# A change to a kernel

A Trainium2 kernel in raw Bass. Each change is traced through the code before it is run; then its result is given, and at the end why.

## The inputs

From the reference program:

~~~python
kernel_name = 'mk_adj_preln_d1_adj_512_a08dc8'
_drawn_inputs = setup_inputs
def setup_inputs(seed: int = 0):
    np.random.seed(seed)
    _w = jnp.asarray
    def _rec_inputs():
        import jax
        import jax.numpy as jnp
        _gk = jax.random.key(seed)
        x = -0.0002928 + 1 * jax.random.normal(jax.random.fold_in(_gk, 1), (8, 2048, 512), jnp.float32)
        _a = jax.random.bernoulli(jax.random.fold_in(_gk, 2), 0.00195312, (8, 2048, 2048))
        _a = jnp.logical_or(_a, jnp.swapaxes(_a, -1, -2))
        _a = jnp.logical_or(_a, jnp.eye(2048, dtype=bool))
        adj = _a.astype(jnp.int32)
        return x, adj
    x, adj = _rec_inputs()
    def _L0_gnn_setup():
        import jax, jax.numpy as jnp
        import numpy as np
        NEG_SLOPE = 0.2
        key = jax.random.key(seed)
        k1, k2, k3, k4, k5 = jax.random.split(key, 5)
        B, N, H = (8, 1024, 512)
        node_features = jax.random.normal(k1, (B, N, H), dtype=jnp.float32)
        adjacency_matrix = jax.random.randint(k2, (B, N, N), 0, 2, dtype=jnp.int32)
        scale = 1.0 / np.sqrt(2 * H)
        attn_w_src = jax.random.uniform(k3, (H,), jnp.float32, -scale, scale)
        attn_w_dst = jax.random.uniform(k4, (H,), jnp.float32, -scale, scale)
        attn_b = jax.random.uniform(k5, (1,), jnp.float32, -scale, scale)
        return {'node_features': node_features, 'adjacency_matrix': adjacency_matrix, 'attn_w_src': attn_w_src, 'attn_w_dst': attn_w_dst, 'attn_b': attn_b}
    _L0_gnn_all = _L0_gnn_setup()
    _L0_gnn_in = {k: v for k, v in _L0_gnn_all.items() if k in ('attn_w_src', 'attn_w_dst', 'attn_b', )}
    del _L0_gnn_all
    return {
        "x": x,
        "adj": adj,
        "L0_gnn_attn_w_src": _L0_gnn_in["attn_w_src"],
        "L0_gnn_attn_w_dst": _L0_gnn_in["attn_w_dst"],
        "L0_gnn_attn_b": _L0_gnn_in["attn_b"],
    }
def setup_inputs(seed=0):
    import zlib
    import numpy as np
    out = dict(_drawn_inputs(seed))
    spreads = {}
    factors = {}
    for name, (base, spread) in spreads.items():
        noise = np.random.default_rng([zlib.crc32(name.encode()), seed]).standard_normal(out[name].shape)
        drawn = base * np.exp(spread * noise) if base else spread * noise
        out[name] = jnp.asarray(drawn.astype(out[name].dtype))
    for name, factor in factors.items():
        out[name] = (out[name] * factor).astype(out[name].dtype)
    return out
~~~

## The kernel

This version passes the check below. Parts that the changes do not touch are left out, as marked.

~~~python
from contextlib import ExitStack
import concourse.bass as bass
from concourse import mybir
F32 = mybir.dt.float32
F16 = mybir.dt.float16
BF16 = mybir.dt.bfloat16
I32 = mybir.dt.int32
ALU = mybir.AluOpType
ACT = mybir.ActivationFunctionType
AX = mybir.AxisListType
P = 128
SLOPE = 0.2
STEEP = 1.0 - SLOPE
EPS = 1e-5
P_SCALE = 4096.0
H_SCALE = 512.0
TINY = 2.0 ** -60
ROW_SCALE = 2.0 ** -65
LOWEST = -3.0e38
class Batch:
    def __init__(self, index, units, tiles, quarters, rows, slot, first=False):
        self.index, self.units, self.tiles, self.quarters, self.rows = index, units, tiles, quarters, rows
        self.slot = slot
        self.first = first
def gnn_layer(nc, x, adj, w_src, w_dst, attn_b, out):
    B, N, H = x.shape
    T = N // P
    WIDE = 4
    Q = T // WIDE
    I = WIDE * P
    STEPS = Q * T
    MAIN = 460
    REST = H - MAIN
    HC = H + 2
    AHEAD = 2
# ... lines 36 to 38 left out
    row_scratch = nc.dram_tensor("row_scratch", [B, 2 * T * P], F32, kind="Internal").ap()
    NORM_STEP = [1 + 3 * t for t in range(T)]
    ROWS_STEP = NORM_STEP[-1] + 4
    GATE_STEP = [[q * T + s for s in ((2, 5, 8, 11) if q < Q - 1 else (6, 8, 9, 11))] for q in range(Q)]
    nc.disable_value_cache = True
    with ExitStack() as ctx:
        def sb(name, shape, dt):
            return ctx.enter_context(nc.sbuf_tensor(name, shape, dt))
        def ps(name, shape, dt):
            return ctx.enter_context(nc.psum_tensor(name, shape, dt))
        def sem(name):
            return ctx.enter_context(nc.semaphore(name))
        adj_int = sb("adj_int", [P, 2, N], I32)
        mask = sb("mask", [P, 2, WIDE, N], BF16)
        gate_diag = sb("gate_diag", [P, 2, WIDE, P], BF16)
        h_hi = sb("h_hi", [P, 2, T, HC], F16)
        h_lo = sb("h_lo", [P, 2, T, HC], F16)
        x_norm = sb("x_norm", [P, 4, H], F32)
        x_res = sb("x_res", [P, WIDE, H], F32)
        out_sb = sb("out_sb", [P, WIDE, H], F32)
        h_full = sb("h_full", [P, 2, H], F32)
        prod = sb("prod", [P, 2, H], F32)
# ... lines 61 to 68 left out
        w_src_b = sb("w_src_b", [P, H], F32)
        w_dst_b = sb("w_dst_b", [P, H], F32)
# ... lines 71 to 73 left out
        ident_b = sb("ident_b", [P, P], BF16)
# ... lines 75 to 99 left out
        gate = sb("gate", [P, WIDE], F32)
        rest_sb = sb("rest_sb", [P, WIDE, REST + 1], F32)
        inv_sum = sb("inv_sum", [P, WIDE], F32)
        acc = ps("acc", [P, WIDE, 512], F32)
# ... lines 104 to 106 left out
        weights_loaded = sem("weights_loaded")
        adj_loaded = [sem(f"adj_loaded{i}") for i in range(2)]
        x_norm_loaded = [sem(f"x_norm_loaded{i}") for i in range(4)]
        x_res_loaded = [sem(f"x_res_loaded{i}") for i in range(WIDE)]
        stored = [sem(f"stored{i}") for i in range(WIDE)]
# ... lines 112 to 123 left out
        h_full_ready = sem("h_full_ready")
        h_hi_ready = sem("h_hi_ready")
        h_lo_ready = sem("h_lo_ready")
        prod_ready = sem("prod_ready")
        dot_ready = sem("dot_ready")
# ... lines 129 to 144 left out
        gate_ready = sem("gate_ready")
        gate_diag_ready = sem("gate_diag_ready")
        mask_turned = sem("mask_turned")
        score_ready = sem("score_ready")
        prob_ready = sem("prob_ready")
        prob_hi_ready = sem("prob_hi_ready")
        prob_lo_ready = sem("prob_lo_ready")
        unit_done = sem("unit_done")
        acc_ready = sem("acc_ready")
        inv_ready = sem("inv_ready")
        acc_read = sem("acc_read")
        rest_ready = sem("rest_ready")
        rest_read = sem("rest_read")
        def known_below(n, limit):
            return isinstance(n, int) and n < limit
        def batch_at(n):
            return Batch(n, STEPS * n, T * n, Q * n, N * n, n % 2, n == 0)
        def over_batches(eng, body):
            with eng.Fori(0, B // 2 - 1) as pair:
                held = [eng.snap(pair * (2 * c)) for c in (1, STEPS, T, Q, N)]
                b0, b1, b2 = (Batch(*(h + c * k for h, c in zip(held, (1, STEPS, T, Q, N))), k % 2)
                              for k in range(3))
                body(b0, b1)
                body(b1, b2)
            body(batch_at(B - 2), batch_at(B - 1))
            body(batch_at(B - 1), None)
        first = batch_at(0)
        block = ctx.enter_context(nc.Block())
        @block.sync
        def _(sp):
            def load_x_norm(nb, t):
                if nb.first:
                    if t >= 4:
                        sp.wait_ge(h_full_ready, t - 3)
                else:
                    sp.wait_ge(h_full_ready, nb.tiles + t - 3)
                sp.dma_start(x_norm[:, t % 4, :], x_rows[bass.ds(nb.rows + P * t, P), :]) \
                    .then_inc(x_norm_loaded[t % 4], 16)
            def load_adj(nb, q, k):
                if nb.first and q == 0:
                    if k >= 2:
                        sp.wait_ge(mask_ready, k - 1)
                else:
                    sp.wait_ge(mask_ready, nb.tiles + WIDE * q + k - 1)
                sp.dma_start(adj_int[:, k % 2, :], adj_rows[bass.ds(nb.rows + I * q + P * k, P), :]) \
                    .then_inc(adj_loaded[k % 2], 16)
            def load_x_res(b, q):
                for w in range(WIDE):
                    if not (b.first and q == 0):
                        sp.wait_ge(acc_read, b.tiles + WIDE * q + w + 1)
                    sp.dma_start(x_res[:, w, :], x_rows[bass.ds(b.rows + I * q + P * w, P), :]) \
                        .then_inc(x_res_loaded[w], 16)
            def store(b, q):
                for w in range(WIDE):
                    sp.wait_ge(acc_read, b.tiles + WIDE * (q + 1) + w + 1)
                    sp.dma_start(out_rows[bass.ds(b.rows + I * q + P * w, P), :], out_sb[:, w, :]) \
                        .then_inc(stored[w], 16)
            def write_rows(nb):
                sp.wait_ge(rows_ready, nb.index + 1)
                sp.dma_start(row_scratch[bass.ds(nb.index, 1), :].rearrange("a (r p) -> (a r) p", p=P), rows_sb[:, :]) \
                    .then_inc(rows_written, 16)
            def load_d_row(nb):
                sp.wait_ge(d_top_ready, nb.tiles)
                sp.wait_ge(rows_written, 16 * (nb.index + 1))
                sp.dma_start(d_row[:, :], row_scratch[bass.ds(nb.index, 1), 0:N].partition_broadcast(P)) \
                    .then_inc(d_row_loaded, 16)
            def load_s_row(b, q):
                if not (b.first and q == 0):
                    sp.wait_ge(score_ready, b.units + T * (q - 1) + 1)
                sp.wait_ge(rows_written, 16 * (b.index + 1))
                sp.dma_start(s_row[:, q % 2, :],
                             row_scratch[bass.ds(b.index, 1), N + I * q:N + I * (q + 1)].partition_broadcast(P)) \
                    .then_inc(s_row_loaded[q % 2], 16)
            sp.dma_start(w_src_b[:, :], w_src.rearrange("(a h) -> a h", a=1).partition_broadcast(P)) \
                .then_inc(weights_loaded, 16)
            sp.dma_start(w_dst_b[:, :], w_dst.rearrange("(a h) -> a h", a=1).partition_broadcast(P)) \
                .then_inc(weights_loaded, 16)
            sp.dma_start(bias_b[:, :], attn_b.rearrange("(a h) -> a h", a=1).partition_broadcast(P)) \
                .then_inc(weights_loaded, 16)
# ... lines 224 to 263 left out
        def _(pool):
# ... lines 265 to 267 left out
            pool.wait_ge(const_step, 2)
            nc.gpsimd.memset(row_mul[0:T, :], ROW_SCALE).then_inc(consts_ready, 1)
            nc.gpsimd.affine_select(out=ident_f[:, :], in_=ident_f[:, :], compare_op=ALU.not_equal, fill=1.0,
                                    base=0, pattern=[[-1, P]], channel_multiplier=1).then_inc(const_step, 1)
            pool.wait_ge(const_step, 3)
            nc.gpsimd.tensor_copy(ident_b[:, :], ident_f[:, :]).then_inc(consts_ready, 1)
            nc.gpsimd.tensor_copy(ident_i[:, :], ident_f[:, :]).then_inc(consts_ready, 1)
            nc.gpsimd.memset(h_hi[:, :, :, H:HC], H_SCALE).then_inc(consts_ready, 1)
            pool.wait_ge(weights_loaded, 48)
            pool.nop(nofuse=True)
            nc.gpsimd.tensor_scalar(bias_steep[:, :], bias_b[:, :], STEEP, None, ALU.mult).then_inc(bias_scaled, 1)
            pool.wait_ge(bias_scaled, 1)
            nc.gpsimd.tensor_copy(row_add[:, :], bias_steep[0:2 * T, :]).then_inc(bias_scaled, 1)
            pool.wait_ge(bias_scaled, 2)
            nc.gpsimd.memset(row_add[0:T, :], 0.0).then_inc(consts_ready, 1)
            pool.wait_ge(consts_ready, 6)
            def norm_scalars(nb, t):
                n = nb.tiles + t
                pool.wait_ge(stats_ready, n + 1)
                pool.nop(nofuse=True)
                nc.gpsimd.tensor_scalar(var_eps[:, :], mean_var[:, t % 2, 1:2], EPS, H_SCALE ** -2,
                                        ALU.add, ALU.mult).then_inc(var_ready, 1)
                pool.wait_ge(var_ready, n + 1)
                nc.gpsimd.tensor_tensor(rstd[:, t % 2:t % 2 + 1], var_eps[:, :], minus_half[:, :],
                                        ALU.pow).then_inc(rstd_ready, 1)
                pool.wait_ge(rstd_ready, n + 1)
                nc.gpsimd.tensor_tensor(mean_rstd[:, :], mean_var[:, t % 2, 0:1], rstd[:, t % 2:t % 2 + 1],
                                        ALU.mult).then_inc(mean_rstd_ready, 1)
                pool.wait_ge(mean_rstd_ready, n + 1)
                pool.nop(nofuse=True)
                nc.gpsimd.tensor_scalar(shift[:, t % 2:t % 2 + 1], mean_rstd[:, :], -1.0, None,
                                        ALU.mult).then_inc(shift_ready, 1)
            def norm_products(nb, t):
                n = nb.tiles + t
                pool.wait_ge(h_full_ready, n + 1)
                for v, w in enumerate((w_dst_b, w_src_b)):
                    if not known_below(n, 1):
                        pool.wait_ge(dot_ready, 2 * n - 1 + v)
                    nc.gpsimd.tensor_tensor(prod[:, v, :], h_full[:, t % 2, :], w[:, :],
                                            ALU.mult).then_inc(prod_ready, 1)
                pool.wait_ge(h_hi_ready, n + 1)
                nc.gpsimd.tensor_tensor(h_lo[:, nb.slot, t, 0:H], h_full[:, t % 2, :],
                                        h_hi[:, nb.slot, t, 0:H], ALU.subtract).then_inc(h_lo_ready, 1)
            def batch_scalars(nb):
                pool.wait_ge(d_min_ready, nb.index + 1)
                pool.nop(nofuse=True)
                nc.gpsimd.tensor_scalar(lift_raw[:, :], d_min[:, :], -SLOPE / ROW_SCALE, 1.0,
                                        ALU.mult, ALU.add).then_inc(lift_raw_ready, 1)
                if not nb.first:
                    pool.wait_ge(gate_ready, nb.quarters)
                    pool.wait_ge(exp_bias_ready, nb.index)
                pool.wait_ge(lift_raw_ready, nb.index + 1)
                pool.nop(nofuse=True)
                nc.gpsimd.tensor_scalar(lift[:, :], lift_raw[:, :], 1.0, None, ALU.max).then_inc(lift_ready, 1)
                pool.wait_ge(dot_ready, 2 * nb.tiles + 2 * T)
                pool.nop(nofuse=True)
                nc.gpsimd.tensor_scalar(s_steep[:, :], dots[:, T:2 * T], STEEP, bias_steep[:, 0:1],
                                        ALU.mult, ALU.add).then_inc(s_steep_ready, 1)
            def fix_adj(nb, q, k):
                t = WIDE * q + k
                pool.wait_ge(adj_loaded[k % 2], 8 * nb.tiles + 16 * (t // 2 + 1))
                nc.gpsimd.tensor_tensor(adj_int[:, k % 2, t * P:(t + 1) * P], adj_int[:, k % 2, t * P:(t + 1) * P],
                                        ident_i[:, :], ALU.add).then_inc(adj_fixed, 1)
            def gates(nb, q):
                g = nb.quarters + q
                pool.wait_ge(d_top_ready, WIDE * (g + 1))
                pool.nop(nofuse=True)
                nc.gpsimd.tensor_scalar(d_max[:, :], d_top[:, :], TINY, 1.0 / ROW_SCALE,
                                        ALU.add, ALU.mult).then_inc(d_max_ready, 1)
                pool.wait_ge(d_max_ready, g + 1)
                pool.wait_ge(s_steep_ready, nb.index + 1)
                pool.nop(nofuse=True)
                nc.gpsimd.tensor_scalar(w_low[:, :], d_max[:, :], SLOPE, None, ALU.mult).then_inc(w_parts_ready, 1)
                nc.gpsimd.tensor_scalar(w_high[:, :], d_max[:, :], STEEP, None, ALU.mult).then_inc(w_parts_ready, 1)
                pool.wait_ge(w_parts_ready, 2 * (g + 1))
                nc.gpsimd.tensor_tensor(w_sum[:, :], w_high[:, :], s_steep[:, WIDE * q:WIDE * (q + 1)],
                                        ALU.add).then_inc(w_sum_ready, 1)
                pool.wait_ge(w_sum_ready, g + 1)
                pool.nop(nofuse=True)
                nc.gpsimd.tensor_scalar(w_pos[:, :], w_sum[:, :], 0.0, None, ALU.max).then_inc(w_pos_ready, 1)
                pool.wait_ge(w_pos_ready, g + 1)
                nc.gpsimd.tensor_tensor(w_max[:, :], w_low[:, :], w_pos[:, :], ALU.add).then_inc(w_max_ready, 1)
                pool.wait_ge(w_max_ready, g + 1)
                pool.wait_ge(lift_ready, nb.index + 1)
                pool.nop(nofuse=True)
                nc.gpsimd.tensor_scalar(gate[:, :], w_max[:, :], lift[:, 0:1], -1.0 / TINY,
                                        ALU.add, ALU.mult).then_inc(gate_ready, 1)
                pool.wait_ge(gate_ready, g + 1)
                if not known_below(g, 2):
                    pool.wait_ge(mask_turned, T * (g - 1) + 1)
                pool.nop(nofuse=True)
                for k in range(WIDE):
                    nc.gpsimd.tensor_scalar(gate_diag[:, q % 2, k, :], ident_b[:, :], gate[:, k:k + 1], None,
                                            ALU.mult).then_inc(gate_diag_ready, 1)
            for t in range(T):
                norm_scalars(first, t)
                norm_products(first, t)
            batch_scalars(first)
            for k in range(WIDE):
                fix_adj(first, 0, k)
            gates(first, 0)
            def steps(b, after):
                for s in range(STEPS):
                    q = s // T
                    nq, nb = (q + 1, b) if q < Q - 1 else (0, after)
                    if after:
                        for t in range(T):
                            if s == NORM_STEP[t]:
                                norm_scalars(after, t)
                            if s == NORM_STEP[t] + 1:
                                norm_products(after, t)
                        if s == ROWS_STEP + 3:
                            batch_scalars(after)
                    if nq > 0 or after:
                        for k in range(WIDE):
                            if s == GATE_STEP[q][k] - 1:
                                fix_adj(nb, nq, k)
                        if s == GATE_STEP[q][-1]:
                            gates(nb, nq)
            over_batches(pool, steps)
        @block.scalar
        def _(act):
            def normalise(nb, t):
                n = nb.tiles + t
                act.wait_ge(x_norm_loaded[t % 4], 4 * nb.tiles + 16 * (t // 4 + 1))
                act.wait_ge(shift_ready, n + 1)
                if not known_below(n, 2):
                    act.wait_ge(h_lo_ready, n - 1)
                nc.scalar.activation(h_full[:, t % 2, :], x_norm[:, t % 4, :], ACT.Relu,
                                     bias=shift[:, t % 2:t % 2 + 1],
                                     scale=rstd[:, t % 2:t % 2 + 1]).then_inc(h_full_ready, 1)
                act.wait_ge(h_full_ready, n + 1)
                if not nb.first:
                    act.wait_ge(unit_done, nb.units - STEPS + 1)
                nc.scalar.activation(h_hi[:, nb.slot, t, 0:H], h_full[:, t % 2, :],
                                     ACT.Copy).then_inc(h_hi_ready, 1)
            def sum_products(nb, t):
                n = nb.tiles + t
                for v in range(2):
                    act.wait_ge(prod_ready, 2 * n + v + 1)
                    if t == 0 and v == 0 and not nb.first:
                        act.wait_ge(rows_turned, nb.index)
                        act.wait_ge(s_steep_ready, nb.index)
                        act.wait_ge(d_steep_ready, nb.index)
                        act.wait_ge(exp_bias_ready, nb.index)
                    nc.scalar.activation(prod_junk[:, v, :], prod[:, v, :], ACT.Copy, scale=1.0 / H_SCALE,
                                         accum_out=dots[:, v * T + t:v * T + t + 1]).then_inc(dot_ready, 1)
            def set_exp_bias(nb):
                if not nb.first:
                    act.wait_ge(prob_ready, nb.units)
                act.wait_ge(lift_ready, nb.index + 1)
                act.wait_ge(dot_ready, 2 * nb.tiles + 2 * T)
                nc.scalar.activation(exp_bias[:, :], dots[:, 0:T], ACT.Identity,
                                     bias=lift[:, 0:1]).then_inc(exp_bias_ready, 1)
            def probabilities(b, s):
                u = b.units + s
                j = s % T
                act.wait_ge(score_ready, u + 1)
                if s == 0:
                    act.wait_ge(exp_bias_ready, b.index + 1)
                if not known_below(u, 2):
                    act.wait_ge(prob_lo_ready, u - 1)
                nc.scalar.activation(prob[:, s % 2, :], score[:, s % 2, :], ACT.Exp,
                                     bias=exp_bias[:, j:j + 1]).then_inc(prob_ready, 1)
                act.wait_ge(prob_ready, u + 1)
                nc.scalar.activation(prob_hi[:, s % 4, :], prob[:, s % 2, :], ACT.Copy,
                                     scale=P_SCALE).then_inc(prob_hi_ready, 1)
            for t in range(T):
                normalise(first, t)
                sum_products(first, t)
            set_exp_bias(first)
            for s in range(AHEAD):
                probabilities(first, s)
# ... lines 441 to 450 left out
                                normalise(after, t)
                            if s == NORM_STEP[t] + 2:
                                sum_products(after, t)
            over_batches(act, steps)
        @block.vector
        def _(dve):
            def norm_stats(nb, t):
                n = nb.tiles + t
                dve.wait_ge(x_norm_loaded[t % 4], 4 * nb.tiles + 16 * (t // 4 + 1))
                nc.vector.bn_stats(stats[:, t % 2, :], x_norm[:, t % 4, :]).then_inc(stats_raw, 1)
                dve.wait_ge(stats_raw, n + 1)
                if not known_below(n, 2):
                    dve.wait_ge(shift_ready, n - 1)
                dve.nop(nofuse=True)
                nc.vector.bn_aggr(mean_var[:, t % 2, :], stats[:, t % 2, :]).then_inc(stats_ready, 1)
            def take_rows(nb):
                dve.wait_ge(consts_ready, 6)
                dve.wait_ge(rows_turned, nb.index + 1)
                if not nb.first:
                    dve.wait_ge(rows_written, 16 * nb.index)
                nc.vector.tensor_scalar(rows_sb[:, :], rows_ps[0:2 * T, 0:P], row_mul[:, 0:1], row_add[:, 0:1],
                                        ALU.mult, ALU.add).then_inc(rows_ready, 1)
            def take_d_min(nb):
                dve.wait_ge(d_row_loaded, 16 * (nb.index + 1))
                if not nb.first:
                    dve.wait_ge(lift_raw_ready, nb.index)
                nc.vector.tensor_reduce(d_min[:, :], d_row[:, :], AX.X, ALU.min).then_inc(d_min_ready, 1)
            def mask_and_max(nb, q, k):
                t = WIDE * q + k
                n = nb.tiles + t
                g = nb.quarters + q
                dve.wait_ge(adj_fixed, n + 1)
                if not known_below(g, 2):
                    dve.wait_ge(mask_turned, T * (g - 1) + 1)
                nc.vector.tensor_scalar(mask[:, q % 2, k, :], adj_int[:, k % 2, :], 0.0, TINY,
                                        ALU.is_equal, ALU.max).then_inc(mask_ready, 1)
                dve.wait_ge(mask_ready, n + 1)
                dve.wait_ge(d_row_loaded, 16 * (nb.index + 1))
                if not known_below(g, 1):
                    dve.wait_ge(d_max_ready, g)
                if not known_below(n, 1):
                    dve.wait_ge(d_top_ready, n)
                dve.nop(nofuse=True)
                nc.vector.tensor_tensor_reduce(max_junk[:, :], d_row[:, :], mask[:, q % 2, k, :], 1.0, LOWEST,
                                               ALU.subtract, ALU.max, d_top[:, k:k + 1]).then_inc(d_top_ready, 1)
            def set_d_steep(nb):
                if not nb.first:
                    dve.wait_ge(score_ready, nb.units)
                dve.wait_ge(dot_ready, 2 * nb.tiles + 2 * T)
                nc.vector.tensor_scalar(d_steep[:, :], dots[:, 0:T], -STEEP, None,
                                        ALU.mult).then_inc(d_steep_ready, 1)
            def scores(b, s):
                u = b.units + s
                q, j = s // T, s % T
                if s == 0:
                    dve.wait_ge(d_steep_ready, b.index + 1)
                if j == 0:
                    dve.wait_ge(s_row_loaded[q % 2], 8 * b.quarters + 16 * (q // 2 + 1))
                dve.wait_ge(mask_turned, u + 1)
                if not known_below(u, 2):
                    dve.wait_ge(prob_ready, u - 1)
                nc.vector.scalar_tensor_tensor(score[:, s % 2, :], s_row[:, q % 2, :], d_steep[:, j:j + 1],
                                               gate_ps[s % 2][:, 0:I], ALU.max, ALU.add).then_inc(score_ready, 1)
            def low_halves(b, s):
                u = b.units + s
                dve.wait_ge(prob_hi_ready, u + 1)
                nc.vector.scalar_tensor_tensor(prob_lo[:, s % 4, :], prob[:, s % 2, :], P_SCALE,
                                               prob_hi[:, s % 4, :], ALU.mult,
                                               ALU.subtract).then_inc(prob_lo_ready, 1)
            def take_rest(b, q):
                g = b.quarters + q
                dve.wait_ge(rest_ready, g + 1)
                dve.wait_ge(acc_read, WIDE * g + WIDE)
                nc.vector.tensor_copy(rest_sb[:, :, :], acc_rest[:, 0:WIDE * (REST + 1)]
                                      .rearrange("p (w c) -> p w c", w=WIDE)).then_inc(rest_read, 1)
                dve.wait_ge(rest_read, g + 2)
                nc.vector.reciprocal(inv_sum[:, :], rest_sb[:, :, REST]).then_inc(inv_ready, 1)
            def finish(b, q, w):
                if w < WIDE - 1:
                    dve.wait_ge(acc_ready, (WIDE - 1) * b.quarters + (WIDE - 1) * q + w + 1)
                else:
                    dve.wait_ge(unit_done, b.units + T * (q + 1))
                if w == 0:
                    dve.wait_ge(inv_ready, b.quarters + q + 1)
                dve.wait_ge(x_res_loaded[w], 16 * b.quarters + 16 * (q + 1))
                dve.wait_ge(stored[w], 16 * b.quarters + 16 * (q + 1))
                nc.vector.scalar_tensor_tensor(out_sb[:, w, MAIN:H], rest_sb[:, w, 0:REST], inv_sum[:, w:w + 1],
                                               x_res[:, w, MAIN:H], ALU.mult, ALU.add)
                nc.vector.scalar_tensor_tensor(out_sb[:, w, 0:MAIN], acc[:, w, 0:MAIN], inv_sum[:, w:w + 1],
                                               x_res[:, w, 0:MAIN], ALU.mult, ALU.add).then_inc(acc_read, 1)
            dve.sem_inc(acc_read, WIDE)
            dve.sem_inc(rest_read, 1)
            for w in range(WIDE):
                dve.sem_inc(stored[w], 16)
            for t in range(T):
                norm_stats(first, t)
            take_rows(first)
            set_d_steep(first)
            take_d_min(first)
            for k in range(WIDE):
                mask_and_max(first, 0, k)
            scores(first, 0)
            scores(first, 1)
            low_halves(first, 0)
            def steps(b, after):
                for s in range(STEPS):
                    q = s // T
                    nq, nb = (q + 1, b) if q < Q - 1 else (0, after)
                    a = s + AHEAD
                    if s % T == 0 and q > 0:
                        finish(b, q - 1, WIDE - 1)
                    if a == STEPS and after:
                        set_d_steep(after)
                    if a < STEPS or after:
                        scores(b if a < STEPS else after, a % STEPS)
                    if a - 1 < STEPS or after:
                        low_halves(b if a - 1 < STEPS else after, (a - 1) % STEPS)
                    if after:
                        for t in range(T):
# ... lines 570 to 576 left out
                        for k in range(WIDE):
                            if s == GATE_STEP[q][k]:
                                mask_and_max(nb, nq, k)
                    if s % T == T - 1:
                        take_rest(b, q)
                        for w in range(WIDE - 1):
                            finish(b, q, w)
                finish(b, Q - 1, WIDE - 1)
            over_batches(dve, steps)
        @block.tensor
        def _(pe):
            def turn_rows(nb):
                pe.wait_ge(dot_ready, 2 * nb.tiles + 2 * T)
                if not nb.first:
                    pe.wait_ge(rows_ready, nb.index)
                nc.tensor.transpose(rows_ps[0:2 * T, 0:P], dots[:, :], ident_f[:, :]).then_inc(rows_turned, 1)
            def turn_masks(b, s):
                u = b.units + s
                q, j = s // T, s % T
                if j == 0:
                    pe.wait_ge(gate_diag_ready, b.tiles + WIDE * (q + 1))
                    pe.wait_ge(mask_ready, b.tiles + WIDE * (q + 1))
                if not known_below(u, 2):
                    pe.wait_ge(score_ready, u - 1)
                for k in range(WIDE):
                    last = nc.tensor.matmul(gate_ps[s % 2][:, k * P:(k + 1) * P],
                                            mask[:, q % 2, k, j * P:(j + 1) * P], gate_diag[:, q % 2, k, :],
                                            start=True, stop=True)
                last.then_inc(mask_turned, 1)
            def multiply(b, s):
                u = b.units + s
                q, j = s // T, s % T
                if s == 0:
                    pe.wait_ge(h_lo_ready, b.tiles + T)
                pe.wait_ge(prob_hi_ready, u + 1)
                pe.wait_ge(prob_lo_ready, u + 1)
                hi = h_hi[:, b.slot, j, :]
                lo = h_lo[:, b.slot, j, :]
                start, stop = j == 0, j == T - 1
                if start:
                    pe.wait_ge(rest_read, b.quarters + q + 1)
                for w in range(WIDE):
                    p_hi = prob_hi[:, s % 4, w * P:(w + 1) * P]
                    p_lo = prob_lo[:, s % 4, w * P:(w + 1) * P]
                    c = w * (REST + 1)
                    rest = acc_rest[:, c:c + REST + 1]
                    nc.tensor.matmul(rest, p_hi, hi[:, MAIN:H + 1], start=start and w == 0, stop=False,
                                     skip_group_check=True)
                    nc.tensor.matmul(acc_rest[:, c:c + REST], p_hi, lo[:, MAIN:H], start=False, stop=False,
                                     skip_group_check=True)
                    last = nc.tensor.matmul(rest, p_lo, hi[:, MAIN:H + 1], start=False, stop=stop,
                                            skip_group_check=True)
                if stop:
                    last.then_inc(rest_ready, 1)
                for w in range(WIDE):
                    if start:
                        pe.wait_ge(acc_read, b.tiles + WIDE * q + w + 1)
                    p_hi = prob_hi[:, s % 4, w * P:(w + 1) * P]
                    p_lo = prob_lo[:, s % 4, w * P:(w + 1) * P]
                    main = acc[:, w, 0:MAIN]
                    nc.tensor.matmul(main, p_hi, hi[:, 0:MAIN], start=start, stop=False)
                    nc.tensor.matmul(main, p_hi, lo[:, 0:MAIN], start=False, stop=False)
                    last = nc.tensor.matmul(main, p_lo, hi[:, 0:MAIN], start=False, stop=stop)
                    if stop and w < WIDE - 1:
                        last.then_inc(acc_ready, 1)
                last.then_inc(unit_done, 1)
            pe.wait_ge(consts_ready, 6)
            turn_rows(first)
            turn_masks(first, 0)
            turn_masks(first, 1)
            def steps(b, after):
                for s in range(STEPS):
                    a = s + AHEAD
                    if s == ROWS_STEP and after:
                        turn_rows(after)
                    if a < STEPS or after:
                        turn_masks(b if a < STEPS else after, a % STEPS)
                    multiply(b, s)
            over_batches(pe, steps)
_INS = ["x", "adj", "L0_gnn_attn_w_src", "L0_gnn_attn_w_dst", "L0_gnn_attn_b"]
def kernel(**inputs):
# ... lines 658 to 663 left out
    for name in _INS:
        a = _np.ascontiguousarray(inputs[name])
        arrays[f"in_{name}_dram"] = a
        args.append(nc.dram_tensor(f"in_{name}_dram", a.shape, _mybir.dt.from_np(a.dtype), kind="ExternalInput").ap())
    x = arrays["in_x_dram"]
    args.append(nc.dram_tensor("out_0_dram", x.shape, _mybir.dt.from_np(x.dtype), kind="ExternalOutput").ap())
# ... lines 670 to 673 left out
~~~

## The check

Each version is built for the chip and then run in the instruction-level simulator with its race detector on. The run must end, and the outputs must be finite and agree with the reference within bounds. A version can fail by a data race, a semaphore race, a deadlock, NaN or inf, wrong values, a read of memory that it has not written, or a refusal by the build. The simulator fills memory that was never written with NaN and refuses most reads of bytes that still belong to an earlier tile.

## Change 1, to the kernel above

~~~diff
--- before.py
+++ after.py
@@ -152,9 +152,11 @@
         unit_done = sem("unit_done")
         acc_ready = sem("acc_ready")
         inv_ready = sem("inv_ready")
-        acc_read = sem("acc_read")
+        acc_read = [sem(f"acc_read{w}") for w in range(WIDE)]
         rest_ready = sem("rest_ready")
         rest_read = sem("rest_read")
+        rest_added = sem("rest_added")
+        x_added = [sem(f"x_added{w}") for w in range(WIDE)]
         def known_below(n, limit):
             return isinstance(n, int) and n < limit
         def batch_at(n):
@@ -188,15 +190,21 @@
                     sp.wait_ge(mask_ready, nb.tiles + WIDE * q + k - 1)
                 sp.dma_start(adj_int[:, k % 2, :], adj_rows[bass.ds(nb.rows + I * q + P * k, P), :]) \
                     .then_inc(adj_loaded[k % 2], 16)
+            def wait_result(g, w):
+                if w % 2 == 0:
+                    sp.wait_ge(acc_read[w], g + 2)
+                else:
+                    sp.wait_ge(x_added[w], g + 1)
+                sp.wait_ge(rest_added, g + 2)
             def load_x_res(b, q):
                 for w in range(WIDE):
                     if not (b.first and q == 0):
-                        sp.wait_ge(acc_read, b.tiles + WIDE * q + w + 1)
+                        wait_result(b.quarters + q - 1, w)
                     sp.dma_start(x_res[:, w, :], x_rows[bass.ds(b.rows + I * q + P * w, P), :]) \
                         .then_inc(x_res_loaded[w], 16)
             def store(b, q):
                 for w in range(WIDE):
-                    sp.wait_ge(acc_read, b.tiles + WIDE * (q + 1) + w + 1)
+                    wait_result(b.quarters + q, w)
                     sp.dma_start(out_rows[bass.ds(b.rows + I * q + P * w, P), :], out_sb[:, w, :]) \
                         .then_inc(stored[w], 16)
             def write_rows(nb):
@@ -350,15 +358,17 @@
                 pool.wait_ge(w_max_ready, g + 1)
                 pool.wait_ge(lift_ready, nb.index + 1)
                 pool.nop(nofuse=True)
+                if not known_below(g, 1):
+                    pool.wait_ge(gate_diag_ready, g)
+                    pool.nop(nofuse=True)
                 nc.gpsimd.tensor_scalar(gate[:, :], w_max[:, :], lift[:, 0:1], -1.0 / TINY,
                                         ALU.add, ALU.mult).then_inc(gate_ready, 1)
-                pool.wait_ge(gate_ready, g + 1)
-                if not known_below(g, 2):
-                    pool.wait_ge(mask_turned, T * (g - 1) + 1)
-                pool.nop(nofuse=True)
-                for k in range(WIDE):
-                    nc.gpsimd.tensor_scalar(gate_diag[:, q % 2, k, :], ident_b[:, :], gate[:, k:k + 1], None,
-                                            ALU.mult).then_inc(gate_diag_ready, 1)
+            def add_x(b, q, w):
+                g = b.quarters + q
+                pool.wait_ge(acc_read[w], g + 2)
+                pool.wait_ge(x_res_loaded[w], 16 * g + 16)
+                nc.gpsimd.tensor_tensor(out_sb[:, w, 0:MAIN], out_sb[:, w, 0:MAIN], x_res[:, w, 0:MAIN],
+                                        ALU.add).then_inc(x_added[w], 1)
             for t in range(T):
                 norm_scalars(first, t)
                 norm_products(first, t)
@@ -378,12 +388,17 @@
                                 norm_products(after, t)
                         if s == ROWS_STEP + 3:
                             batch_scalars(after)
+                    if s % T == 0 and q > 0:
+                        add_x(b, q - 1, 1)
+                        add_x(b, q - 1, 3)
                     if nq > 0 or after:
                         for k in range(WIDE):
                             if s == GATE_STEP[q][k] - 1:
                                 fix_adj(nb, nq, k)
                         if s == GATE_STEP[q][-1]:
                             gates(nb, nq)
+                add_x(b, Q - 1, 1)
+                add_x(b, Q - 1, 3)
             over_batches(pool, steps)
         @block.scalar
         def _(act):
@@ -425,13 +440,21 @@
                 act.wait_ge(score_ready, u + 1)
                 if s == 0:
                     act.wait_ge(exp_bias_ready, b.index + 1)
-                if not known_below(u, 2):
-                    act.wait_ge(prob_lo_ready, u - 1)
                 nc.scalar.activation(prob[:, s % 2, :], score[:, s % 2, :], ACT.Exp,
                                      bias=exp_bias[:, j:j + 1]).then_inc(prob_ready, 1)
                 act.wait_ge(prob_ready, u + 1)
                 nc.scalar.activation(prob_hi[:, s % 4, :], prob[:, s % 2, :], ACT.Copy,
                                      scale=P_SCALE).then_inc(prob_hi_ready, 1)
+            def scale_result(b, q, w):
+                g = b.quarters + q
+                act.wait_ge(inv_ready, g + 1)
+                act.wait_ge(stored[w], 16 * g + 16)
+                if w < WIDE - 1:
+                    act.wait_ge(acc_ready, (WIDE - 1) * g + w + 1)
+                else:
+                    act.wait_ge(unit_done, b.units + T * (q + 1))
+                nc.scalar.activation(out_sb[:, w, 0:MAIN], acc[:, w, 0:MAIN], ACT.Copy,
+                                     scale=inv_sum[:, w:w + 1]).then_inc(acc_read[w], 1)
             for t in range(T):
                 normalise(first, t)
                 sum_products(first, t)
@@ -451,6 +474,9 @@
                                 normalise(after, t)
                             if s == NORM_STEP[t] + 2:
                                 sum_products(after, t)
+                    if s % T == T - 1:
+                        scale_result(b, s // T, 1)
+                        scale_result(b, s // T, 3)
             over_batches(act, steps)
         @block.vector
         def _(dve):
@@ -507,8 +533,6 @@
                 if j == 0:
                     dve.wait_ge(s_row_loaded[q % 2], 8 * b.quarters + 16 * (q // 2 + 1))
                 dve.wait_ge(mask_turned, u + 1)
-                if not known_below(u, 2):
-                    dve.wait_ge(prob_ready, u - 1)
                 nc.vector.scalar_tensor_tensor(score[:, s % 2, :], s_row[:, q % 2, :], d_steep[:, j:j + 1],
                                                gate_ps[s % 2][:, 0:I], ALU.max, ALU.add).then_inc(score_ready, 1)
             def low_halves(b, s):
@@ -520,27 +544,44 @@
             def take_rest(b, q):
                 g = b.quarters + q
                 dve.wait_ge(rest_ready, g + 1)
-                dve.wait_ge(acc_read, WIDE * g + WIDE)
+                dve.wait_ge(rest_added, g + 1)
                 nc.vector.tensor_copy(rest_sb[:, :, :], acc_rest[:, 0:WIDE * (REST + 1)]
                                       .rearrange("p (w c) -> p w c", w=WIDE)).then_inc(rest_read, 1)
                 dve.wait_ge(rest_read, g + 2)
+                for w in range(1, WIDE, 2):
+                    dve.wait_ge(acc_read[w], g + 1)
                 nc.vector.reciprocal(inv_sum[:, :], rest_sb[:, :, REST]).then_inc(inv_ready, 1)
             def finish(b, q, w):
-                if w < WIDE - 1:
-                    dve.wait_ge(acc_ready, (WIDE - 1) * b.quarters + (WIDE - 1) * q + w + 1)
-                else:
-                    dve.wait_ge(unit_done, b.units + T * (q + 1))
-                if w == 0:
-                    dve.wait_ge(inv_ready, b.quarters + q + 1)
-                dve.wait_ge(x_res_loaded[w], 16 * b.quarters + 16 * (q + 1))
-                dve.wait_ge(stored[w], 16 * b.quarters + 16 * (q + 1))
-                nc.vector.scalar_tensor_tensor(out_sb[:, w, MAIN:H], rest_sb[:, w, 0:REST], inv_sum[:, w:w + 1],
-                                               x_res[:, w, MAIN:H], ALU.mult, ALU.add)
+                g = b.quarters + q
+                dve.wait_ge(acc_ready, (WIDE - 1) * g + w + 1)
+                dve.wait_ge(inv_ready, g + 1)
+                dve.wait_ge(x_res_loaded[w], 16 * g + 16)
+                dve.wait_ge(stored[w], 16 * g + 16)
                 nc.vector.scalar_tensor_tensor(out_sb[:, w, 0:MAIN], acc[:, w, 0:MAIN], inv_sum[:, w:w + 1],
-                                               x_res[:, w, 0:MAIN], ALU.mult, ALU.add).then_inc(acc_read, 1)
-            dve.sem_inc(acc_read, WIDE)
+                                               x_res[:, w, 0:MAIN], ALU.mult, ALU.add).then_inc(acc_read[w], 1)
+            def finish_rest(b, q):
+                g = b.quarters + q
+                for w in range(WIDE):
+                    if w % 2:
+                        dve.wait_ge(x_res_loaded[w], 16 * g + 16)
+                        dve.wait_ge(stored[w], 16 * g + 16)
+                    last = nc.vector.scalar_tensor_tensor(out_sb[:, w, MAIN:H], rest_sb[:, w, 0:REST],
+                                                          inv_sum[:, w:w + 1], x_res[:, w, MAIN:H],
+                                                          ALU.mult, ALU.add)
+                last.then_inc(rest_added, 1)
+            def diagonals(nb, q):
+                g = nb.quarters + q
+                dve.wait_ge(gate_ready, g + 1)
+                if not known_below(g, 2):
+                    dve.wait_ge(mask_turned, T * (g - 1) + 1)
+                for k in range(WIDE):
+                    last = nc.vector.tensor_scalar(gate_diag[:, q % 2, k, :], ident_b[:, :], gate[:, k:k + 1],
+                                                   None, ALU.mult)
+                last.then_inc(gate_diag_ready, 1)
             dve.sem_inc(rest_read, 1)
+            dve.sem_inc(rest_added, 1)
             for w in range(WIDE):
+                dve.sem_inc(acc_read[w], 1)
                 dve.sem_inc(stored[w], 16)
             for t in range(T):
                 norm_stats(first, t)
@@ -557,12 +598,13 @@
                     q = s // T
                     nq, nb = (q + 1, b) if q < Q - 1 else (0, after)
                     a = s + AHEAD
-                    if s % T == 0 and q > 0:
-                        finish(b, q - 1, WIDE - 1)
                     if a == STEPS and after:
                         set_d_steep(after)
                     if a < STEPS or after:
                         scores(b if a < STEPS else after, a % STEPS)
+                    if s % T == T - 1:
+                        take_rest(b, q)
+                        finish(b, q, 0)
                     if a - 1 < STEPS or after:
                         low_halves(b if a - 1 < STEPS else after, (a - 1) % STEPS)
                     if after:
@@ -577,11 +619,11 @@
                         for k in range(WIDE):
                             if s == GATE_STEP[q][k]:
                                 mask_and_max(nb, nq, k)
+                        if s == GATE_STEP[q][-1] + 2:
+                            diagonals(nb, nq)
                     if s % T == T - 1:
-                        take_rest(b, q)
-                        for w in range(WIDE - 1):
-                            finish(b, q, w)
-                finish(b, Q - 1, WIDE - 1)
+                        finish(b, q, 2)
+                        finish_rest(b, q)
             over_batches(dve, steps)
         @block.tensor
         def _(pe):
@@ -594,10 +636,8 @@
                 u = b.units + s
                 q, j = s // T, s % T
                 if j == 0:
-                    pe.wait_ge(gate_diag_ready, b.tiles + WIDE * (q + 1))
+                    pe.wait_ge(gate_diag_ready, b.quarters + q + 1)
                     pe.wait_ge(mask_ready, b.tiles + WIDE * (q + 1))
-                if not known_below(u, 2):
-                    pe.wait_ge(score_ready, u - 1)
                 for k in range(WIDE):
                     last = nc.tensor.matmul(gate_ps[s % 2][:, k * P:(k + 1) * P],
                                             mask[:, q % 2, k, j * P:(j + 1) * P], gate_diag[:, q % 2, k, :],
@@ -608,8 +648,6 @@
                 q, j = s // T, s % T
                 if s == 0:
                     pe.wait_ge(h_lo_ready, b.tiles + T)
-                pe.wait_ge(prob_hi_ready, u + 1)
-                pe.wait_ge(prob_lo_ready, u + 1)
                 hi = h_hi[:, b.slot, j, :]
                 lo = h_lo[:, b.slot, j, :]
                 start, stop = j == 0, j == T - 1
@@ -630,7 +668,7 @@
                     last.then_inc(rest_ready, 1)
                 for w in range(WIDE):
                     if start:
-                        pe.wait_ge(acc_read, b.tiles + WIDE * q + w + 1)
+                        pe.wait_ge(acc_read[w], b.quarters + q + 1)
                     p_hi = prob_hi[:, s % 4, w * P:(w + 1) * P]
                     p_lo = prob_lo[:, s % 4, w * P:(w + 1) * P]
                     main = acc[:, w, 0:MAIN]
@@ -649,6 +687,7 @@
                     a = s + AHEAD
                     if s == ROWS_STEP and after:
                         turn_rows(after)
+                    pe.wait_ge(prob_lo_ready, b.units + s + 1)
                     if a < STEPS or after:
                         turn_masks(b if a < STEPS else after, a % STEPS)
                     multiply(b, s)
~~~

### Trace

1. The diff, hunk by hunk.
 - Semaphores: `acc_read` becomes a list of four; `rest_added` and `x_added[0..3]` are new.
 - sync: `wait_result(g, w)` replaces the single `acc_read` wait in `load_x_res` and `store` (`x_res`, `out_sb`).
 - gpsimd `gates`: a wait on `gate_diag_ready` >= g is added before `gate` is written. The waits on `gate_ready` and `mask_turned`, and the four `gate_diag` writes, go. `add_x` is new (`out_sb`, `x_res`).
 - gpsimd `steps`: calls of `add_x` for w = 1 and 3.
 - scalar: the `prob_lo_ready` wait goes from `probabilities`; `scale_result` is new (`acc`, `inv_sum`, `out_sb`) and is called at `s % T == T - 1`.
 - vector: the `prob_ready` wait goes from `scores`; `take_rest` and `finish` are recounted; `finish_rest` and `diagonals` are new; the seeds are rewritten.
 - vector `steps`: `take_rest` and `finish(b, q, 0)` move before `low_halves`; `diagonals(nb, nq)` is called at `GATE_STEP[q][-1] + 2`; `finish(b, q, 2)` and `finish_rest` close the quarter.
 - tensor: `gate_diag_ready` is waited at `b.quarters + q + 1`; the `score_ready` and prob waits become one `prob_lo_ready` wait in `steps`; `acc_read[w]` is waited by slot.

2. Semaphore seeds. `dve.sem_inc(acc_read[w], 1)`, `rest_added` 1, `rest_read` 1 and `stored[w]` 16. For g = 0, `multiply` waits `acc_read[w]` >= 1 and `take_rest` waits `rest_added` >= 1, both met by seeds. `store` of g = 0 waits `acc_read[w]` >= 2 for even w, `x_added[w]` >= 1 for odd w, and `rest_added` >= 2. Each needs the first real increment. For g = 31 (B = 8, Q = 4) these are 33, 32 and 33, one increment per quarter each. The counts agree.

3. Is `out_sb` complete when stored? For odd w, scalar writes columns 0:460 behind `stored[w]` and increments `acc_read[w]`; gpsimd waits `acc_read[w]` >= g + 2, adds in place and increments `x_added[w]`. Vector writes 460:512 in `finish_rest`. `wait_result` covers both. For even w, `finish` and `finish_rest` are covered in the same way. The operands of `add_x` are SBUF tensors, legal for gpsimd; scalar may read PSUM `acc`.

4. Can `inv_sum` be overwritten too early? The reciprocal waits `acc_read[1]` and `acc_read[3]` >= g + 1, so scalar has finished quarter g - 1. Vector's own readers end with `finish_rest`, counted by `rest_added` >= g + 1 before the copy. This closes.

5. Do the removed probability waits leave a slot open? Before `scores(u)` on the vector queue comes `low_halves(u - 2)`, issued in the step before; it waits `prob_hi_ready` >= u - 1, and `prob_hi` of u - 2 follows its `prob`. So the score slot has been read by then. `prob` slot u % 2 is reused only after `score_ready` >= u + 1, from an instruction behind `low_halves(u - 2)` on the vector queue, which the Trainium skill's PSUM page calls strict FIFO. On the tensor queue, `prob_lo_ready` >= s + 1 implies `prob_hi_ready` >= s + 1 and `score_ready` >= s + 1, which covers gate_ps slot (s + 2) % 2. Nothing is left open here.

6. Now `gate_diag`. Who writes it, and when first? In the old code `gates(first, 0)` in the gpsimd prologue wrote all four blocks and raised `gate_diag_ready` to 4. The new `gates` ends at `.then_inc(gate_ready, 1)`. The only writer left is `diagonals` on vector, with one increment at its last block.

7. Where is `diagonals` called? The one call in the diff is `if s == GATE_STEP[q][-1] + 2: diagonals(nb, nq)` inside vector's `steps`, under `nq > 0 or after`. For batch 0, q = 0, `GATE_STEP[0]` is (2, 5, 8, 11), so it runs at s = 13 with nq = 1, that is g = 1. No trip of that loop gives g = 0: nq = 0 occurs only with `nb = after`, whose quarters are at least 4.

8. Does the prologue call it outside the shown diff lines? The hunk starting at old line 520 has 27 lines against 44, so it ends at old 546 / new 587, `norm_stats(first, t)`. The next hunk starts at old 557 / new 598, `q = s // T`. Ten lines stand between on both sides. They are printed in the kernel: `take_rows(first)`, `set_d_steep(first)`, `take_d_min(first)`, the `mask_and_max(first, 0, k)` loop of two lines, `scores(first, 0)`, `scores(first, 1)`, `low_halves(first, 0)`, `def steps`, `for s`. None calls `diagonals`, and none was added.

9. Run the start by hand. Tensor: `turn_rows(first)`, then `turn_masks(first, 0)` with j = 0 executes `pe.wait_ge(gate_diag_ready, b.quarters + q + 1)`, that is >= 1. The value is 0. Vector: masks 0..3 are written, `mask_ready` reaches 4, `d_top_ready` 4; then `scores(first, 0)` executes `dve.wait_ge(mask_turned, u + 1)`, that is >= 1. `mask_turned` is incremented only by the last matmul in `turn_masks`, behind the tensor wait. The first `diagonals` call on vector lies after this `scores` in the same stream.

10. Could something else raise `gate_diag_ready`? The left-out lines in gpsimd (265 to 267), scalar (441 to 450) and vector (570 to 576) are unchanged. In the old count, 4 per quarter matched exactly `b.tiles + WIDE * (q + 1)`, leaving no place for a further increment. The printed lines seed `acc_read`, `rest_added`, `rest_read` and `stored`, not `gate_diag_ready`. So it stays 0.

11. What do the others do meanwhile? Gpsimd finishes `gates(first, 0)` (g = 0 skips the new wait), raises `gate_ready` to 1 and goes into `steps`, where its work cannot release vector. Scalar waits `score_ready` >= 1 in `probabilities(first, 0)`. Sync can only load ahead.

12. Does another fault come earlier? Before the block only normalisation, row turning, masks and scalars of batch 0 run, with unchanged ordering; `gate_diag` is never read, since the tensor wait guards it. The stop is the same on every schedule. The forecast is a deadlock between tensor waiting for `gate_diag_ready` >= 1 and vector waiting for `mask_turned` >= 1, in the first quarter of batch 0.

Verdict before the run: it deadlocks (chance of passing: 3 in 100).

### Result

The version deadlocked.

~~~text
DeadlockException: Deadlock detected!
simulate(): machine quiescent with 8 timeline(s) still parked — deadlock:
  Core 0: DVE waits for PE, PE waits for DVE.
  The program has branches, so an instruction said to be still to come may never run.
  Core 0: DVE is stuck at I-11161 (TensorScalarPtr, kernel.py:536): mask_turned (Sem151) is 0 and must be >= 1. PE I-17123 (Matmult, kernel.py:642) would add 1, but comes 4 instructions after I-17119, where PE is stuck; 255 more instructions would add to it.
  Core 0: PE is stuck at I-17119 (EventSemaphore, just before kernel.py:642): gate_diag_ready (Sem150) is 0 and must be >= 1. DVE I-11612 (TensorScalarPtr, kernel.py:578) would add 1, but comes 136 instructions after I-11161, where DVE is stuck; 14 more instructions would add to it.
  Core 0: SP is stuck at I-25469 (FusedRegOps, just before kernel.py:191): mask_ready (Sem142) is 4 and must be >= 5. DVE I-11241 (TensorScalarPtr, kernel.py:511) would add 1, but comes 25 instructions after I-11161, where DVE is stuck; 59 more instructions would add to it.
  Core 0: ACT is stuck at I-6646 (EventSemaphore, just before kernel.py:443): score_ready (Sem152) is 0 and must be >= 1. DVE I-11161 (TensorScalarPtr, kernel.py:536) would add 1, but DVE is stuck at it; 255 more instructions would add to it.
  Core 0: PL is stuck at I-3101 (EventSemaphore, just before kernel.py:296): stats_ready (Sem123) is 16 and must be >= 17. DVE I-11216 (BNStatsAggregate, kernel.py:491) would
~~~

## Trying a fix

Steps 6 to 9 found this fault: PE is stuck on `gate_diag_ready`, 0 of 1, and DVE at `scores(first, 0)` on `mask_turned`, 0 of 1. The repair must supply the missing `diagonals(first, 0)` on DVE after the prologue masks and before that call.

~~~diff
--- before.py
+++ after.py
@@ -591,4 +591,5 @@
             for k in range(WIDE):
                 mask_and_max(first, 0, k)
+            diagonals(first, 0)
             scores(first, 0)
             scores(first, 1)
~~~

`gates(first, 0)` needs only `d_top_ready` at 4 and earlier scalars, so `gate_ready` reaches 1 and the new call raises `gate_diag_ready` to 1. PE then turns the first masks. Later calls give one increment per quarter, matching both waits. The remaining risk is a hidden stop: sync now waits for `x_added`, raised by gpsimd between its normalisation steps, while the order of sync's left-out lines is unknown. The printed counts agree, so a pass is likely. Chance of passing: 90 in 100.

The patched version passed the check.

The pass confirms that the missing call was the fault and that the sync order feared in the forecast does not stop the run; the patched version was not run on a chip. It cures the fault and gives up nothing of the change: `scores(first, 0)` needs these diagonals anyway, and the write stays on vector. The check found no further fault in it. No run tested the change's other hunks one by one.

## Why change 1 failed

The deciding rule comes from the code and the message: an engine executes its stream in order, so an increment later in a stalled stream cannot release that stall. Before the change gpsimd wrote the first diagonals in its own prologue, on a stream that did not wait for `mask_turned` there. A chip would hang too: the Trainium skill's page on debugging hangs names unsatisfiable semaphore waits as a cause.

The trace in hindsight. The forecast of the trace was right, and by the real cause. Steps 6 to 9 decided it, and they hold: the message confirms the crossed waits and the scalar stop at `score_ready`.

Step 7 takes vector's guard `nq > 0 or after` from lines left out there. Step 10 leans on left-out lines being unchanged, and lists those of gpsimd, scalar and vector but not sync's; the message, which finds `gate_diag_ready` still at 0 and names a vector instruction as the one that would raise it, settles that doubt. The failing run stopped too early to test steps 2 to 5. The patched version keeps all the lines that they argue about, and its pass agrees with them, though it tests none of them alone.

To carry over. When a producer moves from one engine's helper to another engine, check that every earlier call, the prologue's for the first quarter included, has a counterpart, and that it stands before the first wait in the new engine's stream that depends on it.
